# A change to a kernel

A Trainium2 kernel in raw Bass. Each change is traced through the code before it is run; then its result is given, and at the end why.

## The inputs

From the reference program:

~~~python
kernel_name = 'mk_seq_preln_d2_jaxref_r8_7814f9'
~~~

The reference program's inputs, by name, type and shape:

~~~text
L0_attn_x: float32 [8, 512, 128]
L0_attn_w: float32 [384, 128]
L0_attn_w_out: float32 [128, 128]
L0_ffn_router_w: float32 [8, 128]
L0_ffn_w1: float32 [8, 128, 512]
L0_ffn_b1: float32 [8, 512]
L0_ffn_w2: float32 [8, 512, 128]
L0_ffn_b2: float32 [8, 128]
L1_attn_w_attn: float32 [128, 144]
L1_attn_w_proj: float32 [128, 128]
L1_ffn_w_freq_real: float32 [128, 128]
L1_ffn_w_freq_imag: float32 [128, 128]
L1_ffn_bias: float32 [128]
~~~

## The kernel

This version passes the check below. Parts that the changes do not touch are left out, as marked.

~~~python
from contextlib import ExitStack
import concourse.bass as bass
from concourse import mybir
F32 = mybir.dt.float32
BF16 = mybir.dt.bfloat16
U32 = mybir.dt.uint32
I32 = mybir.dt.int32
ALU = mybir.AluOpType
ACT = mybir.ActivationFunctionType
AX = mybir.AxisListType
P = 128
HEADS = 16
# ... lines 13 to 16 left out
class Signal:
    START = 1
    def __init__(self, sem, per, step=1):
        self.sem, self.per, self.step = sem, per, step
    def at(self, turn, nth):
        return turn * (self.per * self.step) + (nth * self.step + self.START)
    def total(self, raised):
        return raised + self.START
def build(nc, x_in, w_qkv, w_out, router_w, w1, b1, w2, b2, w_attn, w_proj, wf_re, wf_im, f_bias,
          consts, out, layout):
    B, T, D = x_in.shape
    E, _, H = w1.shape
    NT = T // P
    L = D // HEADS
    CAP = max(1, int(T * 2.0 / E) + 1)
    HC = H // P
    SCALE = float(L) ** -0.5
    BE = B * E
# ... lines 35 to 37 left out
    NQ = HEADS // 4
    QB = 3
    with ExitStack() as ctx:
# ... lines 41 to 51 left out
        x_sb = sb("x_sb", [P, B, NT, D])
# ... lines 53 to 68 left out
        preset = sb("preset", [P, 16])
# ... lines 70 to 79 left out
        fb_sb = sb("fb_sb", [P, D])
# ... lines 81 to 86 left out
        st6 = sb("st6", [P, 2, NT, 6])
        mv = sb("mv", [P, B, NT, 2])
        sd = sb("sd", [P, B, NT])
        rstd = sb("rstd", [P, B, NT])
        shift1 = sb("shift1", [P, B, NT])
        xln = sb("xln", [P, NT, D])
# ... lines 93 to 112 left out
        s_shift = signal("ln1_shift")
# ... lines 114 to 122 left out
        def x_loads(sp, i):
            for b in range(i * B // 2, (i + 1) * B // 2):
                sp.dma_start(x_sb[:, b], x_in[b].rearrange("(k p) d -> p k d", p=P)).then_inc(s_x[i].sem, 16)
        def prep_sync(sp):
            x_loads(sp, 0)
            sp.dma_start(cst[:, :], consts).then_inc(s_c.sem, 16)
            x_loads(sp, 1)
# ... lines 130 to 133 left out
            ):
                sp.dma_start(dst, src).then_inc(s_we.sem, 16)
            sp.dma_start(b2rep[:, :, :], b2.rearrange("(a e) d -> a e d", a=1).broadcast_to([P, E, D])).then_inc(s_we.sem, 16)
        def prep_act(q):
            for dst, src in (
# ... lines 139 to 147 left out
                (fb_sb[:, :], f_bias.rearrange("(a d) -> a d", a=1).broadcast_to([P, D])),
# ... lines 149 to 173 left out
        def prep_dve(dve):
# ... lines 175 to 185 left out
            nc.vector.tensor_scalar(m_sb[:, :], bank[5][:, 0:D], 1.0 / D, None, ALU.mult).then_inc(s_prep_v.sem, 1)
# ... lines 187 to 192 left out
        def act_preset(act, func):
            n = next(preset_column)
            nc.scalar.activation(preset[:, n:n + 1], ident[:, 0:1], func)
        ln_ve, ln_sd, ln_rstd = signal("ln_var_eps"), signal("ln_std"), signal("ln_rstd")
        class LayerNorm:
            def __init__(self, tag, nth):
                self.nth = nth
                self.six = signal(f"{tag}_bn_stats")
                self.mv = signal(f"{tag}_mean_var")
# ... lines 202 to 208 stand in the diff
                    for k in range(NT):
                        ins = nc.vector.bn_stats(st6[:, r, k, :], x_sb[:, first + r, k, :])
                ins.then_inc(self.six.sem, 1)
# ... lines 212 to 218 stand in the diff
                self.dve_inverse(dve)
            def dve_var_eps(self, dve, turns):
                dve.wait_ge(self.mv.sem, self.mv.total(turns))
                nc.vector.tensor_scalar(sd[:, :, :], mv[:, :, :, 1], EPS, None, ALU.add).then_inc(self.ve.sem, 1)
            def dve_inverse(self, dve):
                dve.wait_ge(self.sd.sem, self.sd.total(self.nth))
                nc.vector.reciprocal(rstd[:, :, :], sd[:, :, :]).then_inc(self.rstd.sem, 1)
                dve.wait_ge(self.rstd.sem, self.rstd.total(self.nth))
            def act_std(self, act):
                act_preset(act, ACT.Sqrt)
                act.wait_ge(self.ve.sem, self.ve.total(self.nth))
                nc.scalar.activation(sd[:, :, :], sd[:, :, :], ACT.Sqrt).then_inc(self.sd.sem, 1)
        ln1, ln2, ln3, ln4 = (LayerNorm(f"ln{n}", n) for n in range(1, 5))
        A = lambda name, per=1: signal("lin_" + name, per)
        a_xln, a_xTp, a_xT = A("xln", NT), A("xT_psum"), A("xT")
# ... lines 234 to 267 left out
        def dve_lin_qsum(dve, b):
            dve.wait_ge(a_qe.sem, a_qe.at(b, 1))
            dve.wait_ge(a_den.sem, a_den.at(b, 0))
            nc.vector.tensor_reduce(qsum[:, :], by_head(qe[:, :, :]), AX.X, ALU.add).then_inc(a_qsum.sem, 1)
        def dve_lin_den(dve, b):
# ... lines 273 to 275 left out
            nc.vector.tensor_tensor(by_head(den[:, :, :]), psN[:, :].rearrange("p (kh l) -> p kh l", l=L),
                                    qsum[:, :].unsqueeze(2).broadcast_to([P, NT * HEADS, L]),
                                    ALU.mult).then_inc(a_den.sem, 1)
            dve.wait_ge(a_den.sem, a_den.at(b, 1))
            nc.vector.reciprocal(den[:, :, :], den[:, :, :]).then_inc(a_rden.sem, 1)
        def dve_lin_prod(dve, b, k):
# ... lines 282 to 284 left out
            nc.vector.tensor_tensor(
                prod[:, k % 2, :].rearrange("p (h m l) -> p h m l", l=L, m=L),
                wide[:, :].rearrange("p (h m l) -> p h m l", l=L, m=L),
                qs[:, k, :].rearrange("p (h l) -> p h l", l=L).unsqueeze(2).broadcast_to([P, HEADS, L, L]), ALU.mult).then_inc(a_prod.sem, 1)
        def dve_lin_reduce(dve, b, k):
# ... lines 290 to 292 left out
            nc.vector.tensor_reduce(
                y_in[:, k, :], prod[:, k % 2, :].rearrange("p (hm l) -> p hm l", l=L), AX.X, ALU.add).then_inc(a_red.sem, 1)
        def dve_lin_state(dve, b):
            dve.wait_ge(a_stp.sem, a_stp.at(b, 1))
            dve.wait_ge(a_yTp.sem, a_yTp.at(b, 0))
            nc.vector.tensor_tensor(state[:, :, :], psS[:, 0:(NT - 1) * D].rearrange("p (k d) -> p k d", d=D),
                                    blockdiag.unsqueeze(1).broadcast_to([P, NT - 1, D]), ALU.mult).then_inc(a_st.sem, 1)
        def dve_lin_residual(dve, b):
            dve.wait_ge(a_o.sem, a_o.at(b, 1))
            nc.vector.tensor_tensor(x_sb[:, b, :, :], x_sb[:, b, :, :],
                                    psN[:, :].rearrange("p (k d) -> p k d", d=D), ALU.add).then_inc(a_x.sem, 1)
        def dve_lin_logits(dve, b):
            dve.wait_ge(a_lgp.sem, a_lgp.at(b, 1))
            dve.wait_ge(a_lr.sem, a_lr.at(b, 1))
            nc.vector.tensor_tensor(lg[:, b], lg[:, b], psR.rearrange("p (k e) -> p k e", e=E), ALU.add).then_inc(a_lg.sem, 1)
        def dve_lin_stats(dve, b):
            dve.wait_ge(a_x.sem, a_x.at(b, 1))
            ln2.dve_sequences(dve, b)
# ... lines 311 to 346 left out
        def act_lin_xln(act, b):
            act.wait_ge(a_xTp.sem, a_xTp.at(b, 0))
            for k in range(NT):
                nc.scalar.activation(xln[:, k, :], x_sb[:, b, k, :], ACT.Identity, bias=shift1[:, b, k:k + 1],
                                     scale=rstd[:, b, k:k + 1]).then_inc(a_xln.sem, 1)
# ... lines 352 to 355 left out
        def act_lin_kx_qv(act, b, par, k, first=False):
            act.wait_ge(a_qkv.sem, a_qkv.at(b, k + 1))
            if k == 0 and not first:
# ... lines 359 to 363 left out
            nc.scalar.activation(kx[:, par, k, :], psq[:, 0:D], ACT.Exp, scale=SCALE).then_inc(a_kx.sem, 1)
            nc.scalar.activation(qv[:, par, k, :], psq[:, D:3 * D + E], ACT.Copy).then_inc(a_qv.sem, 1)
        def act_lin_qe(act, b):
            act.wait_ge(a_qc.sem, a_qc.at(b, 1))
            act.wait_ge(a_qs.sem, a_qs.at(b, 0))
            nc.scalar.activation(qe[:, :, :], q_sh[:, :, :], ACT.Exp, scale=SCALE).then_inc(a_qe.sem, 1)
# ... lines 370 to 389 left out
        def lin_act(act):
            act.wait_ge(s_shift.sem, s_shift.total(1))
            act_lin_xln(act, 0)
            act_lin_xT(act, 0)
            for k in range(NT):
                act_lin_kx_qv(act, 0, 0, k, first=True)
# ... lines 396 to 399 left out
            with nc.scalar.Fori(1, B // 2 - 1) as i:
# ... lines 401 to 405 left out
        def pool_lin_keys(pool, b, par):
            pool.wait_ge(a_kx.sem, a_kx.at(b, NT))
            waits_end(pool)
            nc.gpsimd.tensor_scalar(kx[:, par], kx[:, par], 1e-6, None, ALU.add).then_inc(a_kxe.sem, 1)
        def pool_lin_shift(pool, b, par):
# ... lines 411 to 413 left out
            nc.gpsimd.tensor_tensor(q_sh[:, :, :].rearrange("p k (h l) -> p k h l", l=L), queries(par),
                                    qmax[:, :].rearrange("p (k h) -> p k h", h=HEADS).unsqueeze(3)
                                    .broadcast_to([P, NT, HEADS, L]), ALU.subtract).then_inc(a_qc.sem, 1)
        def pool_lin_logits(pool, b, par):
            pool.wait_ge(a_qv.sem, a_qv.at(b, NT))
            waits_end(pool)
            nc.gpsimd.tensor_tensor(lg[:, b], qv[:, par, :, 2 * D:2 * D + E],
                                    sd[:, b, :].unsqueeze(2).broadcast_to([P, NT, E]), ALU.mult).then_inc(a_lr.sem, 1)
        def pool_lin_qs(pool, b):
# ... lines 423 to 425 left out
            nc.gpsimd.tensor_tensor(qs[:, :, :], qe[:, :, :], den[:, :, :], ALU.mult).then_inc(a_qs.sem, 1)
        def pool_lin_outer(pool, b, par, k, first=False):
# ... lines 428 to 431 left out
            elif not first:
                pool.wait_ge(a_cum.sem, a_cum.at(b - 1, NT + k - 1))
            shape = [P, HEADS, L, L]
            nc.gpsimd.tensor_tensor(
                kv[:, k % 2, :].rearrange("p (h m l) -> p h m l", l=L, m=L),
                kx[:, par, k, :].rearrange("p (h l) -> p h l", l=L).unsqueeze(2).broadcast_to(shape),
                values(par, k).rearrange("p (h m) -> p h m", m=L).unsqueeze(3).broadcast_to(shape),
                ALU.mult).then_inc(a_kv.sem, 1)
# ... lines 440 to 450 left out
        def lin_pool(pool):
# ... lines 452 to 454 left out
            pool_lin_outer(pool, 0, 0, 0, first=True)
            pool_lin_outer(pool, 0, 0, 1, first=True)
            with nc.gpsimd.Fori(0, B // 2 - 1) as i:
# ... lines 458 to 461 left out
        def pe_lin_xT(pe, b, first=False):
            pe.wait_ge(a_xln.sem, a_xln.at(b, NT))
            if not first:
                pe.wait_ge(a_qsT.sem, a_qsT.at(b - 1, 0))
            for k in range(NT):
                ins = nc.tensor.transpose(psT[:, k * P:(k + 1) * P], xln[:, k, :], ident)
# ... lines 468 to 476 left out
        def pe_lin_key_sums(pe, b, par, first=False):
            pe.wait_ge(a_kxe.sem, a_kxe.at(b, 1))
            if not first:
# ... lines 480 to 550 left out
        def lin_pe(pe):
            pe_lin_xT(pe, 0, first=True)
            for k in range(NT):
                pe_lin_qkv(pe, 0, k)
            pe_lin_key_sums(pe, 0, 0, first=True)
# ... lines 556 to 558 left out
            with nc.tensor.Fori(1, B // 2 - 1) as i:
# ... lines 560 to 566 left out
        r_xln = R("xln", NT)
# ... lines 568 to 587 left out
        first = scratch("first", [P, BE])
# ... lines 589 to 606 left out
        def route_dve(dve):
            nc.vector.scalar_tensor_tensor(out=shift1[:, :, :], in0=mv[:, :, :, 0], scalar=-1.0, in1=rstd[:, :, :],
                                           op0=ALU.mult, op1=ALU.mult).then_inc(s_shift.sem, 1)
            rows = lg[:, :, :, :].rearrange("p b k e -> p (b k) e")
            spread = lambda t: t.unsqueeze(2).broadcast_to([P, B * NT, E])
            dve.wait_ge(a_lg.sem, a_lg.total(B))
            nc.vector.tensor_tensor(rows, rows, spread(rstd[:, :, :].rearrange("p b k -> p (b k)")),
                                    ALU.mult).then_inc(r_soft.sem, 1)
# ... lines 615 to 617 left out
            nc.vector.tensor_tensor(rows, rows, spread(rmax[:, :]), ALU.subtract).then_inc(r_soft.sem, 1)
            dve.wait_ge(r_exp.sem, r_exp.total(1))
            nc.vector.tensor_reduce(rmax[:, :], rows, AX.X, ALU.add).then_inc(r_soft.sem, 1)
# ... lines 621 to 623 left out
            for j in range(NT // 2):
                nc.vector.tensor_tensor(sc[:, j].rearrange("p a b e -> p b a e"), lg[:, :, j::NT // 2, :],
                                        rmax[:, :].rearrange("p (b k) -> p b k", k=NT)[:, :, j::NT // 2].unsqueeze(3)
                                        .broadcast_to([P, B, 2, E]), ALU.mult).then_inc(r_soft.sem, 1)
# ... lines 628 to 641 left out
            for rows, take in ((slice(0, BE), slice(0, P)), (slice(BE, P), slice(P, 0, -1))):
                nc.vector.tensor_copy(lists[rows, 0, :], slot_v[rows, take])
                ins = nc.vector.tensor_scalar(lists[rows, 1, :], slot_t[rows, take], half_base[rows, :], None, ALU.add)
            ins.then_inc(r_row.sem, 1)
            nc.vector.tensor_copy(ends[:, :, 0], slot_v[:, 0:P + 1:P])
            nc.vector.tensor_scalar(ends[:, :, 1], slot_t[:, 0:P + 1:P], half_base[:, :], None, ALU.add).then_inc(r_row.sem, 1)
# ... lines 648 to 653 left out
            nc.vector.tensor_tensor(first[:, :], val_a, flat, ALU.is_ge).then_inc(r_merge.sem, 1)
            nc.vector.tensor_tensor(apart[:, :], row_a, row_f[:, :], ALU.subtract).then_inc(r_merge.sem, 1)
            dve.wait_ge(r_merge.sem, r_merge.total(4))
            nc.vector.tensor_tensor(apart[:, :], apart[:, :], first[:, :], ALU.mult).then_inc(r_merge.sem, 1)
            dve.wait_ge(r_merge.sem, r_merge.total(5))
            nc.vector.tensor_tensor(row_f[:, :], apart[:, :], row_f[:, :], ALU.add).then_inc(r_merge.sem, 1)
# ... lines 660 to 662 left out
            nc.vector.tensor_tensor(slot_tok[:, :], row_f[:, :], row_base, ALU.subtract).then_inc(r_slotT.sem, 1)
# ... lines 664 to 669 left out
            nc.vector.tensor_tensor(l_apart[:, :], at[:, 1:2], l_row[:, :], ALU.subtract).then_inc(r_lmerge.sem, 1)
            dve.wait_ge(r_lmerge.sem, r_lmerge.total(4))
            nc.vector.tensor_tensor(last_v[:, :], last_v[:, :], at[:, 0:1], ALU.max).then_inc(r_lmerge.sem, 1)
            nc.vector.tensor_tensor(l_apart[:, :], l_apart[:, :], l_first[:, :], ALU.mult).then_inc(r_lmerge.sem, 1)
            dve.wait_ge(r_lmerge.sem, r_lmerge.total(6))
            nc.vector.tensor_tensor(l_row[:, :], l_apart[:, :], l_row[:, :], ALU.add).then_inc(r_lmerge.sem, 1)
            dve.wait_ge(r_lmerge.sem, r_lmerge.total(7))
            nc.vector.tensor_copy(last_u[:, :], l_row[:, :]).then_inc(r_lastu.sem, 1)
            nc.vector.tensor_tensor(last_t[:, :], l_row[:, :], half_base[0:BE, :], ALU.subtract).then_inc(r_lmerge.sem, 1)
# ... lines 679 to 682 left out
            nc.vector.tensor_scalar(rest_l[:, :], tokens_f[0:BE, :], last_t[:, 0:1], last_v[:, 0:1],
                                    ALU.is_equal, ALU.mult).then_inc(r_last.sem, 1)
# ... lines 685 to 687 left out
        def act_route_xln(act, b, k):
            nc.scalar.activation(rx[:, b, k, :], x_sb[:, b, k, :], ACT.Identity, bias=shift1[:, b, k:k + 1],
                                 scale=rstd[:, b, k:k + 1]).then_inc(r_xln.sem, 1)
        def route_act(act):
            act_preset(act, ACT.Exp)
            act.wait_ge(s_shift.sem, s_shift.total(2))
# ... lines 694 to 696 left out
            nc.scalar.activation(lg[:, :, :, :], lg[:, :, :, :], ACT.Exp).then_inc(r_exp.sem, 1)
# ... lines 698 to 700 left out
            act_preset(act, ACT.Gelu)
# ... lines 702 to 715 left out
        def route_sync(sp):
            for b in range(B):
                sp.wait_ge(r_xln.sem, r_xln.total((b + 1) * NT))
                sp.dma_start(of_sequence(xln_dram, b), rx[:, b]).then_inc(r_xd, 16)
# ... lines 720 to 725 stand in the diff
        m_g = [[count(f"gathered_{par}{half}") for half in range(2)] for par in range(2)]
        m_xgp, m_xg, m_hp, m_h = count("xT_psum"), count("xT"), count("hidden_psum"), count("hidden")
        m_yp, m_y, m_pl = count("y_psum"), count("y_gated"), count("places")
        m_full, m_taken, m_restp = count("side_bank_filled"), count("side_bank_emptied"), count("rest_psum")
        m_sc = {b: count(f"scattered_{b}") for b in BY_DMA}
        m_back = {b: count(f"x_back_{b}") for b in BY_DMA}
        m_done = count("x_updated")
# ... lines 733 to 742 left out
        place = scratch("place", [P, len(BY_PE), T])
        psX, psH, psYe = (bank[0], bank[1]), (wide[:, 0:512], wide[:, 512:1024], bank[5]), (bank[2], bank[7])
        side = bank[6]
        rest_bank = (bank[0], bank[1], bank[5], wide[:, 0:512], wide[:, 512:1024])
        PHASES = 2 * E
        LAST_XT, LAST_HIDDEN, LAST_OUTPUT, LAST_T, REST = 0, 1, 2, 3, 4
        fill_no = {}
        def note_fill(key):
            fill_no[key] = len(fill_no) + 1
        for e in range(E):
            for b in BY_PE if e else ():
                note_fill(("scatter", e - 1, b))
            if e in (LAST_XT, LAST_HIDDEN, LAST_OUTPUT, LAST_T):
                note_fill(("last", e))
            for b in BY_PE if e == REST else ():
                note_fill(("rest", b))
        for b in BY_PE:
            note_fill(("scatter", E - 1, b))
        def moe_sync(sp):
            for b in BY_DMA:
                sp.wait_ge(a_x.sem, a_x.total(B))
                sp.dma_start(of_sequence(x_dram, b), x_sb[:, b]).then_inc(m_xw, 16)
            for b in BY_DMA:
                sp.wait_ge(m_sc[b], 16 * E)
                sp.dma_start(x_sb[:, b], of_sequence(x_dram, b)).then_inc(m_back[b], 16)
# ... lines 768 to 771 left out
        def pool_moe_scatter(pool, e, b):
            if e:
                pool.wait_ge(m_sc[b], 16 * e)
            nc.gpsimd.indirect_dma_start(
                out=x_dram, out_offset=bass.IndirectOffsetOnAxis(ap=row_u[:, b * E + e:b * E + e + 1], axis=0),
                in_=yg[:, e % 2, b, :], in_offset=None, compute_op=ALU.add).then_inc(m_sc[b], 16)
# ... lines 778 to 783 left out
        def moe_pool(pool):
# ... lines 785 to 792 left out
            pool.wait_ge(m_xw, 16 * len(BY_DMA))
            for p in range(PHASES):
# ... lines 795 to 798 left out
                for b in range(half * G, half * G + G):
                    if b in BY_DMA:
# ... lines 801 to 804 left out
        def dve_moe_gated(dve, e, half):
# ... lines 806 to 809 left out
            if e >= 2:
                for b in seqs:
                    if b in BY_DMA:
                        dve.wait_ge(m_sc[b], 16 * (e - 1))
                    else:
                        dve.wait_ge(m_full, fill_no["scatter", e - 2, b])
            seqs = slice(seqs[0], seqs[-1] + 1)
            nc.vector.tensor_tensor(yg[:, e % 2, seqs, :], psYe[half][:, :].rearrange("p (b d) -> p b d", d=D),
                                    b2rep[:, e, :].unsqueeze(1).broadcast_to([P, G, D]), ALU.add).then_inc(m_yb, 1)
            dve.wait_ge(m_yb, 2 * e + half + 1)
            nc.vector.tensor_tensor(yg[:, e % 2, seqs, :], yg[:, e % 2, seqs, :],
                                    gate[:, seqs, e].unsqueeze(2).broadcast_to([P, G, D]), ALU.mult).then_inc(m_y, 1)
        def dve_moe_place(dve, e, j):
            b = BY_PE[j]
            if e == 0:
                dve.wait_ge(r_slotT.sem, r_slotT.total(3))
            else:
                dve.wait_ge(m_full, fill_no["scatter", e - 1, b])
            nc.vector.tensor_scalar(place[:, j, :], tokens_f[:, :], slot_tok[:, b * E + e:b * E + e + 1],
                                    None, ALU.is_equal).then_inc(m_pl, 1)
        def dve_moe_add(dve, key, b):
            dve.wait_ge(m_full, fill_no[key])
            nc.vector.tensor_tensor(x_sb[:, b], x_sb[:, b], side[:, :].rearrange("p (k d) -> p k d", d=D),
                                    ALU.add).then_inc(m_taken, 1)
        def dve_moe_last(dve, stage_no):
            by_seq = seqmask[0:BE, :].unsqueeze(2).broadcast_to([BE, B, D])
            dve.wait_ge(m_full, fill_no["last", stage_no])
            if stage_no == LAST_XT:
                nc.vector.tensor_copy(xlT[:, :], side[:, 0:BE]).then_inc(m_taken, 1)
            elif stage_no == LAST_HIDDEN:
                nc.vector.tensor_tensor(
                    hl_in[:, :, :, :].rearrange("p e c b -> p (e c) b"),
                    side[:, 0:E * HC * B].rearrange("p (n b) -> p n b", b=B),
                    b1T[:, :].unsqueeze(2).broadcast_to([P, E * HC, B]), ALU.add).then_inc(m_taken, 1)
            elif stage_no == LAST_OUTPUT:
                nc.vector.tensor_tensor(ylT[:, :, :].rearrange("p b e -> p e b"),
                                        side[:, 0:BE].rearrange("p (e b) -> p e b", b=B),
                                        b2T[:, :].unsqueeze(2).broadcast_to([P, E, B]), ALU.add).then_inc(m_taken, 1)
# ... lines 848 to 853 stand in the diff
            for p in range(PHASES):
                e, half = divmod(p, 2)
                if p + 2 < PHASES:
                    dve_moe_xT(dve, e + 1, half)
                if half == 0 and e:
                    for b in BY_PE:
                        dve_moe_add(dve, ("scatter", e - 1, b), b)
                if half == 1:
                    for j in range(len(BY_PE)):
                        dve_moe_place(dve, e, j)
                    if ("last", e) in fill_no:
                        dve_moe_last(dve, e)
# ... lines 866 to 885 stand in the diff
                for c in range(HC):
                    act.wait_ge(m_hp, HC * q + c + 1)
                    if q >= 2:
                        act.wait_ge(m_yp, q - 1)
                    nc.scalar.activation(hT[:, half, c, :], psH[(HC * q + c) % 3], ACT.Gelu,
                                         bias=b1T[:, e * HC + c:e * HC + c + 1]).then_inc(m_h, 1)
                    if q == 2 * LAST_HIDDEN + 3 and c == 0:
                        act.wait_ge(m_taken, fill_no["last", LAST_HIDDEN])
# ... lines 894 to 919 left out
        def pe_moe_scatter(pe, e, b):
            pe.wait_ge(m_y, 2 * e + b // G + 1)
            pe.wait_ge(m_pl, len(BY_PE) * e + BY_PE.index(b) + 1)
            pe.wait_ge(m_taken, fill_no["scatter", e, b] - 1)
            for k in range(NT):
                ins = nc.tensor.matmul(side[:, k * D:(k + 1) * D], place[:, BY_PE.index(b), k * P:(k + 1) * P],
                                       yg[:, e % 2, b, :], start=True, stop=True)
            ins.then_inc(m_full, 1)
        def pe_moe_last(pe, stage_no, i):
            if fill_no["last", stage_no] > 1:
                pe.wait_ge(m_taken, fill_no["last", stage_no] - 1)
# ... lines 931 to 956 left out
        def pe_moe_rest_of_dma(pe, j):
# ... lines 958 to 961 left out
            pe_moe_rest(pe, BY_DMA[j], rest_bank[j]).then_inc(m_restp, 1)
        def pe_moe_side(pe, e, half, i):
            if half == 0 and e and i:
                pe_moe_scatter(pe, e - 1, BY_PE[i - 1])
            if half == 1 and ("last", e) in fill_no:
                pe_moe_last(pe, e, i)
            if half == 1 and e == REST and i:
                if i == 1:
                    pe.wait_ge(r_last.sem, r_last.total(1))
                b = BY_PE[i - 1]
                pe.wait_ge(m_taken, fill_no["rest", b] - 1)
# ... lines 973 to 976 left out
        def moe_pe(pe):
# ... lines 978 to 992 left out
            for b in BY_PE:
                pe_moe_scatter(pe, E - 1, b)
        Q = lambda name, per=1, step=1: signal("mqa_" + name, per, step)
        q_init = Q("buffers_set")
        q_xln, q_xTp, q_xT, q_qp = Q("xln", NT), Q("xT_psum"), Q("xT"), Q("q_psum")
# ... lines 998 to 1002 left out
        f_c, f_xln, f_xTp, f_xT, f_yp, f_b, f_x, f_out = (
            F("centered"), F("xln"), F("xT_psum"), F("xT"), F("y_psum"), F("biased"), F("x_updated"), F("stored", 1, 16))
# ... lines 1005 to 1009 left out
        NM = len(max_units)
        PER_QUAD = NM // NQ
# ... lines 1012 to 1037 left out
        fx = scratch("fx", [P, 2, NT, D])
# ... lines 1039 to 1042 left out
        psA, psM2, psE, psO = bank[0], (bank[1], bank[2]), (wide, wide2), bank[7]
# ... lines 1044 to 1055 left out
        for s in (*range(SHIFT_STEP, STEPS), *range(SHIFT_STEP)):
# ... lines 1057 to 1059 left out
            for spot in PLACES:
                n = 0 if spot not in spots else IN_STEP[s] // len(spots) + (spots.index(spot) < IN_STEP[s] % len(spots))
# ... lines 1062 to 1072 left out
        AFTER_TAIL = max_in[RESIDUAL_STEP, "A"].start
        LAST_BEFORE_XT = max(u for u in range(AFTER_TAIL) if unit_bank[u] == 0)
        IN_LAST_TURN = B - 1
        SQRT_STEP = RESIDUAL_STEP + 1
# ... lines 1077 to 1107 stand in the diff
            if j >= 2:
                act.wait_ge(f_yp.sem, f_yp.at(j - 2, 1))
            nc.scalar.activation(fxT[:, j % 2, :], psFT[:, :], ACT.Copy).then_inc(f_xT.sem, 1)
        def pe_filter_xT(pe, j):
# ... lines 1112 to 1114 left out
            for k in range(NT):
                ins = nc.tensor.transpose(psFT[:, k * P:(k + 1) * P], fx[:, j % 2, k, :], ident)
            ins.then_inc(f_xTp.sem, 1)
        def pe_filter_product(pe, j):
            pe.wait_ge(f_xT.sem, f_xT.at(j, 1))
            if j == IN_LAST_TURN:
                pe.wait_ge(q_x.sem, q_x.at(j, 1))
            elif j >= 2:
                pe.wait_ge(f_x.sem, f_x.at(j - 2, 1))
            else:
                pe.wait_ge(q_x.sem, q_x.at(B - 2, 1))
            for k in range(NT):
                ins = nc.tensor.matmul(psFY[j % 2][:, k * D:(k + 1) * D], fxT[:, j % 2, k * P:(k + 1) * P], m_sb[:, :],
                                       start=True, stop=True)
            ins.then_inc(f_yp.sem, 1)
        def fill_k_slots(ops, n):
            return ops(kx3[:, :, :, n, :], kp[:, n].unsqueeze(2).broadcast_to([P, NT, PARTS, L]))
        def split(dve, sig, b, whole, rest, parts, ops=range(2 * PARTS - 1)):
            for n in ops:
# ... lines 1134 to 1138 left out
                else:
                    nc.vector.tensor_tensor(rest, whole if n == 1 else rest, part, ALU.subtract).then_inc(sig.sem, 1)
        def dve_k_parts(dve, b, ops=range(5)):
            dve.wait_ge(q_kv.sem, q_kv.at(b, 1))
            dve.wait_ge(q_kx.sem, q_kx.at(b, 0))
            split(dve, q_kpart, b, kv2[:, :, 0:L], k_rest[:, :, :], [kp[:, n] for n in range(PARTS)], ops)
        def dve_k_slots(dve, b):
            dve.wait_ge(q_kpart.sem, q_kpart.at(b, 5))
            dve.wait_ge(q_kTp.sem, q_kTp.at(b, 0))
            for n in range(PARTS):
                fill_k_slots(nc.vector.tensor_copy, n).then_inc(q_kx.sem, 1)
        def dve_q_parts(dve, b, ops=range(1, 5)):
            split(dve, q_qpart, b, psA[:, :], q_rest[:, :], [qp[:, n] for n in range(PARTS)], ops)
# ... lines 1152 to 1161 left out
        def dve_max(dve, b, units, bank_of):
            for n in units:
                k, h, nh = max_units[n]
                w = P * (k + 1)
                if n == 0:
                    dve.wait_ge(q_mpart.sem, q_mpart.at(b, 0))
                dve.wait_ge(q_smp.sem, q_smp.at(b, n + 1))
                if n >= 4:
                    dve.wait_ge(q_mx.sem, q_mx.at(b, n - 3))
                elif b:
                    dve.wait_ge(q_mx.sem, q_mx.at(b - 1, NM - 3 + n))
                for hh in range(nh):
                    at = slice(hh * w, hh * w + w)
                    ins = nc.vector.tensor_tensor_reduce(
                        out=masked[:, n % 4, at], in0=bank_of(n)[:, at], in1=mask_qk[:, T - w:T], scale=1.0, scalar=LEAST,
                        op0=ALU.add, op1=ALU.max, accum_out=mx[:, k, h + hh:h + hh + 1])
                ins.then_inc(q_mx.sem, 1)
        bank_in_turn = lambda n: bank[unit_bank[n]]
        bank_at_start = lambda n: psM4[n % len(psM4)]
        def dve_shift(dve, b):
            dve.wait_ge(q_mx.sem, q_mx.at(b, NM))
            nc.vector.tensor_scalar(mx[:, :, :], mx[:, :, :], -1.0, None, ALU.mult).then_inc(q_neg.sem, 1)
# ... lines 1184 to 1190 left out
        def dve_divide(dve, b, k):
            dve.wait_ge(q_oTp.sem, q_oTp.at(b, k + 1))
            ps = psM2[k % 2][:, :].rearrange("p (h c) -> p h c", c=32)
            nc.vector.reciprocal(rd[:, k % 2, :], ps[:, :, L]).then_inc(q_rd.sem, 1)
            dve.wait_ge(q_rd.sem, q_rd.at(b, k + 1))
            dve.wait_ge(q_yTp.sem, q_yTp.at(b, 0))
            nc.vector.tensor_tensor(y2[:, k, :].rearrange("p (h l) -> p h l", l=L), ps[:, :, 0:L],
                                    rd[:, k % 2, :].unsqueeze(2).broadcast_to([P, HEADS, L]),
# ... lines 1199 to 1209 stand in the diff
                    if tail and s == RESIDUAL_STEP and place == "C":
                        dve_residual(dve, b - 1)
                    if middle and s == SHIFT_STEP and place == "A":
                        dve_shift(dve, b + 1)
                    if middle and s == SHIFT_STEP + 1 and place == "A":
                        dve_shift_T(dve, b + 1)
                    if middle and s < SHIFT_STEP:
                        dve_max(dve, b + 1, max_in[s, place], bank_in_turn)
                    elif front and s >= SHIFT_STEP:
                        dve_max(dve, b + 2, max_in[s, place], bank_in_turn)
# ... lines 1220 to 1225 left out
                        dve_stats(dve, b - 1)
                    if front and s in Q_SPLIT_STEPS and place in "AC":
                        dve_q_parts(dve, b + 2, (2 * Q_SPLIT_STEPS.index(s) + "AC".index(place) + 1,))
                    if front and s == K_SPLIT_STEP:
# ... lines 1230 to 1253 stand in the diff
            dve_max(dve, 0, range(2 * PER_QUAD, NM), bank_at_start)
            dve_shift(dve, 0)
            dve_shift_T(dve, 0)
# ... lines 1257 to 1264 stand in the diff
                dve_filter_residual(dve, j - 2)
                dve_filter_xln(dve, j)
            for j in range(IN_LAST_TURN - 2, IN_LAST_TURN):
                dve_filter_residual(dve, j)
            for k in range(NT):
                dve_divide(dve, B - 1, k)
# ... lines 1271 to 1278 stand in the diff
            pool.wait_ge(q_p.sem, q_p.at(b, n + 1))
            waits_end(pool)
            nc.gpsimd.affine_select(out=pexp[:, n % 4, :, 0:P], in_=pexp[:, n % 4, :, 0:P],
                                    pattern=[[0, 2], [1, P]], compare_op=ALU.is_ge, fill=0.0, base=0,
                                    channel_multiplier=-1).then_inc(q_pc.sem, 1)
        def mqa_pool(pool):
            with nc.gpsimd.Fori(0, B) as b:
                for n in range(NX):
                    pool_causal(pool, b, n)
# ... lines 1288 to 1294 stand in the diff
            act.wait_ge(q_kvp.sem, q_kvp.at(b, 0))
            nc.scalar.activation(xT[:, :], psA[:, :], ACT.Copy).then_inc(q_xT.sem, 1)
        def act_q_first_part(act, b):
# ... lines 1298 to 1312 left out
        def act_exp(act, b, step, halves=(0, 1)):
            w = T - P * (step % NT)
            for n in (2 * step + half for half in halves):
                act.wait_ge(q_sp.sem, q_sp.at(b, n + 1))
                act.wait_ge(q_av.sem, q_av.at(b, step - 1 if b or step else 0))
                nc.scalar.activation(pexp[:, n % 4, :, 0:w],
                                     psE[n % 2][:, :].rearrange("p (h t) -> p h t", h=2)[:, :, 0:w],
                                     ACT.Exp, scale=SCALE).then_inc(q_p.sem, 1)
# ... lines 1321 to 1324 left out
        def act_yT(act, b):
            act.wait_ge(q_yTp.sem, q_yTp.at(b, 1))
            act.wait_ge(q_prp.sem, q_prp.at(b, 0))
            nc.scalar.activation(y2T[:, :], psM2[0][:, :], ACT.Copy).then_inc(q_yT.sem, 1)
        def act_turn(act, b, tail=True, front=True):
            for s in range(STEPS):
# ... lines 1331 to 1334 left out
                        act_exp(act, b, s + 1, (half,))
                    elif b + 1 < B:
                        act_exp(act, b + 1, 0, (half,))
# ... lines 1338 to 1344 stand in the diff
                if front and s in XLN_STEPS:
                    i = XLN_STEPS.index(s)
                    act_xln(act, b + 2, (2 * i, 2 * i + 1))
# ... lines 1348 to 1350 left out
                    act_q_first_part(act, b + 2)
                if front and s == KV_STEP:
                    act_kv(act, b + 2)
# ... lines 1354 to 1362 stand in the diff
            act.wait_ge(s_zero.sem, s_zero.total(2))
# ... lines 1364 to 1380 stand in the diff
                sp.wait_ge(q_sp.sem, q_sp.at(b - QB, NX))
            for n in range(PARTS):
                sp.wait_ge(q_qpart.sem, q_qpart.at(b, 2 * n + 1))
                for j in range(PARTS):
                    row = (n * PARTS + j) * L
                    sp.dma_start(qT[row:row + L, b % QB, :, :], qp[:, n, :]).then_inc(q_row.sem, 16)
        def sp_shift_rows(sp, b):
            sp.wait_ge(q_mT.sem, q_mT.at(b, 1))
            sp.dma_start(qT[QR:QR + PARTS, b % QB, :, :], mT[:, :]).then_inc(q_mrow.sem, 16)
        def mqa_sync(sp):
            sp.wait_ge(s_zero.sem, s_zero.total(2))
            for b in range(2):
                sp_q_rows(sp, b)
            sp_shift_rows(sp, 0)
            for b in range(B - 1):
                if b + 2 < B:
                    sp_q_rows(sp, b + 2)
                sp_shift_rows(sp, b + 1)
        def pe_xT(pe, b, first=False):
            pe.wait_ge(q_xln.sem, q_xln.at(b, NT))
            if not first:
# ... lines 1402 to 1404 left out
            for k in range(NT):
                ins = nc.tensor.transpose(psA[:, k * P:(k + 1) * P], xln[:, k, :], ident)
# ... lines 1407 to 1490 left out
        def pe_back(pe, b, k):
# ... lines 1492 to 1494 left out
            elif b == B - 1:
                pe.wait_ge(f_x.sem, f_x.at(IN_LAST_TURN - 1 - k, 1))
# ... lines 1497 to 1499 left out
            for qd in range(NQ):
                ins = nc.tensor.transpose(psM2[k % 2][:, qd * P:(qd + 1) * P], oT[:, qd, k * P:(k + 1) * P], ident)
            ins.then_inc(q_oTp.sem, 1)
        def pe_yT(pe, b):
            pe.wait_ge(q_y.sem, q_y.at(b, NT))
            for k in range(NT):
                ins = nc.tensor.transpose(psM2[0][:, k * P:(k + 1) * P], y2[:, k, :], ident)
            ins.then_inc(q_yTp.sem, 1)
        def pe_project(pe, b):
            pe.wait_ge(q_yT.sem, q_yT.at(b, 1))
            for k in range(NT):
                ins = nc.tensor.matmul(psM2[1][:, k * D:(k + 1) * D], y2T[:, k * P:(k + 1) * P], wp_sb[:, :],
                                       start=True, stop=True)
            ins.then_inc(q_prp.sem, 1)
        def pe_turn(pe, b, tail=True, middle=True, front=True):
            for s in range(STEPS):
                for place in PLACES:
                    if place in "AB":
                        half = "AB".index(place)
# ... lines 1519 to 1542 left out
                    if front and (s, place) == (Q_STEP, "B"):
                        pe_q(pe, b + 2)
                    if front and (s, place) == (KV_STEP, "B"):
                        pe_kv(pe, b + 2)
# ... lines 1547 to 1552 stand in the diff
            pe_kT(pe, 0)
# ... lines 1554 to 1559 stand in the diff
            pe_kT(pe, 1)
            pe_max_at_start(pe, range(3 * PER_QUAD, NM))
            pe_shift(pe, 0, True)
            pe_max(pe, 1, range(AHEAD), True)
# ... lines 1564 to 1566 left out
            pe_filter_product(pe, IN_LAST_TURN - 1)
            for k in range(NT):
                pe_back(pe, B - 1, k)
            pe_yT(pe, B - 1)
            pe_project(pe, B - 1)
# ... lines 1572 to 1580 stand in the diff
        def _(sp):
            prep_sync(sp)
            sp.wait_ge(s_started, ALL)
            route_sync(sp)
            moe_sync(sp)
            mqa_sync(sp)
            filter_sync(sp)
        @block.scalar
        def _(act):
# ... lines 1590 to 1592 left out
            ln1.act_std(act)
            act_preset(act, ACT.Exp)
            lin_act(act)
            act.wait_ge(s_started, ALL)
# ... lines 1597 to 1604 stand in the diff
            prep_pe(pe)
            lin_pe(pe)
            pe.wait_ge(s_started, ALL)
# ... lines 1608 to 1611 left out
        def _(dve):
# ... lines 1613 to 1615 left out
            for i in range(B // 2):
                if i % 2 == 0:
                    dve.wait_ge(s_x[i // 2].sem, s_x[i // 2].total(16 * B // 2))
                ln1.dve_sequences(dve, i, 2)
            ln1.dve_var_eps(dve, B // 2)
            prep_dve(dve)
            ln1.dve_inverse(dve)
            nc.vector.scalar_tensor_tensor(out=shift1[:, :, :], in0=mv[:, :, :, 0], scalar=-1.0, in1=rstd[:, :, :],
                                           op0=ALU.mult, op1=ALU.mult).then_inc(s_shift.sem, 1)
            lin_dve(dve)
            dve.wait_ge(s_started, ALL)
# ... lines 1627 to 1633 stand in the diff
            start_signals(pool)
            lin_pool(pool)
            route_pool(pool)
            moe_pool(pool)
            mqa_pool(pool)
def constants():
# ... lines 1640 to 1643 left out
    parts = {
# ... lines 1645 to 1653 left out
        "row_base": np.broadcast_to(512.0 * (np.arange(64) // 8)[None, :], (P, 64)),
# ... lines 1655 to 1658 left out
    layout, at = {}, 0
# ... lines 1660 to 1683 left out
~~~

## The check

Each version is built for the chip and then run in the instruction-level simulator with its race detector on. The run must end, and the outputs must be finite and agree with the reference within bounds. A version can fail by a data race, a semaphore race, a deadlock, NaN or inf, wrong values, a read of memory that it has not written, or a refusal by the build. The simulator fills memory that was never written with NaN and refuses most reads of bytes that still belong to an earlier tile.

## Change 1, to the kernel above

~~~diff
--- before.py
+++ after.py
@@ -202,7 +202,7 @@
                 self.ve, self.sd, self.rstd = ln_ve, ln_sd, ln_rstd
             def dve_sequences(self, dve, i, n=1):
                 self.dve_sequences_of(dve, i, n * i, n)
-            def dve_sequences_of(self, dve, i, first, n=1):
+            def dve_sequences_of(self, dve, i, first, n=1, to=None):
                 dve.wait_ge(self.mv.sem, self.mv.at(i, 0))
                 waits_end(dve)
                 for r in range(n):
@@ -212,7 +212,7 @@
                 dve.wait_ge(self.six.sem, self.six.at(i, 1))
                 for r in range(n):
                     for k in range(NT):
-                        ins = nc.vector.bn_aggr(mv[:, first + r, k, :], st6[:, r, k, :])
+                        ins = nc.vector.bn_aggr(mv[:, first + r if to is None else to, k, :], st6[:, r, k, :])
                 ins.then_inc(self.mv.sem, 1)
             def dve_rstd(self, dve):
                 self.dve_var_eps(dve, B)
@@ -720,6 +720,7 @@
         G = B // 2
         BY_PE = (5, 6, 7)
         BY_DMA = tuple(b for b in range(B) if b not in BY_PE)
+        SEQ = BY_PE + BY_DMA
         count = lambda name: ctx.enter_context(nc.semaphore("moe_" + name))
         m_lg, m_lx, m_lh, m_yb = count("last_gathered"), count("last_xT"), count("last_hidden"), count("biased")
         m_xw = count("x_in_dram")
@@ -848,6 +849,18 @@
             else:
                 nc.vector.tensor_tensor(rest_r[0:BE, :, :], side[0:BE, 0:D].unsqueeze(1).broadcast_to([BE, B, D]),
                                         by_seq, ALU.mult).then_inc(m_taken, 1)
+        def dve_moe_add_rest(dve, b):
+            j = BY_DMA.index(b)
+            dve.wait_ge(m_back[b], 16)
+            dve.wait_ge(m_restp, j + 1)
+            nc.vector.tensor_tensor(x_sb[:, b], x_sb[:, b], rest_bank[j].rearrange("p (k d) -> p k d", d=D),
+                                    ALU.add).then_inc(m_done, 1)
+        def dve_moe_stats(dve, n):
+            if SEQ[n] in BY_PE:
+                dve.wait_ge(m_taken, fill_no["scatter", E - 1, SEQ[n]])
+            else:
+                dve.wait_ge(m_done, BY_DMA.index(SEQ[n]) + 1)
+            ln3.dve_sequences_of(dve, n, SEQ[n], to=n)
         def moe_dve(dve):
             dve_moe_xT(dve, 0, 0)
             dve_moe_xT(dve, 0, 1)
@@ -866,20 +879,6 @@
                     for b in BY_PE if e == REST else ():
                         dve_moe_add(dve, ("rest", b), b)
                 dve_moe_gated(dve, e, half)
-            for b in BY_PE:
-                dve_moe_add(dve, ("scatter", E - 1, b), b)
-            order = BY_PE + BY_DMA
-            for n, b in enumerate(order):
-                if b in BY_PE:
-                    dve.wait_ge(m_taken, fill_no["scatter", E - 1, b])
-                else:
-                    j = BY_DMA.index(b)
-                    dve.wait_ge(m_back[b], 16)
-                    dve.wait_ge(m_restp, j + 1)
-                    nc.vector.tensor_tensor(x_sb[:, b], x_sb[:, b], rest_bank[j].rearrange("p (k d) -> p k d", d=D),
-                                            ALU.add).then_inc(m_done, 1)
-                    dve.wait_ge(m_done, j + 1)
-                ln3.dve_sequences_of(dve, n, b)
         def moe_act(act):
             for q in range(PHASES):
                 e, half = divmod(q, 2)
@@ -1077,31 +1076,33 @@
         FILTER_AT = {s: j for j, s in enumerate((6, 7, 9, 10, 12, 13, 15))}
         assert len(FILTER_AT) == IN_LAST_TURN
         psFT, psFY = bank[0], (bank[1], bank[2])
-        def dve_var_eps(dve, lo, hi):
-            dve.wait_ge(ln4.mv.sem, ln4.mv.total(hi))
-            dve.wait_ge(q_xln.sem, q_xln.at(B, 0))
+        def dve_var_eps(dve, norm, lo, hi):
+            dve.wait_ge(norm.mv.sem, norm.mv.total(hi))
+            if norm is ln4:
+                dve.wait_ge(q_xln.sem, q_xln.at(B, 0))
             nc.vector.tensor_scalar(sd[:, lo:hi, :], mv[:, lo:hi, :, 1], EPS, None, ALU.add).then_inc(ln_ve.sem, 1)
         def dve_inverse(dve, lo, hi, nth):
             dve.wait_ge(ln_sd.sem, ln_sd.total(nth))
             nc.vector.reciprocal(rstd[:, lo:hi, :], sd[:, lo:hi, :]).then_inc(ln_rstd.sem, 1)
             dve.wait_ge(ln_rstd.sem, ln_rstd.total(nth))
-        def act_std(act, lo, hi, nth):
-            act_preset(act, ACT.Sqrt)
+        def act_std(act, lo, hi, nth, preset=True):
+            if preset:
+                act_preset(act, ACT.Sqrt)
             act.wait_ge(ln_ve.sem, ln_ve.total(nth))
             nc.scalar.activation(sd[:, lo:hi, :], sd[:, lo:hi, :], ACT.Sqrt).then_inc(ln_sd.sem, 1)
         def dve_filter_xln(dve, j):
             if j >= 2:
                 dve.wait_ge(f_xTp.sem, f_xTp.at(j - 2, 1))
             token = lambda a: a.unsqueeze(2).broadcast_to([P, NT, D])
-            nc.vector.tensor_tensor(fx[:, j % 2], x_sb[:, j], token(mv[:, j, :, 0]), ALU.subtract).then_inc(f_c.sem, 1)
+            nc.vector.tensor_tensor(fx[:, j % 2], x_sb[:, SEQ[j]], token(mv[:, j, :, 0]), ALU.subtract).then_inc(f_c.sem, 1)
             dve.wait_ge(f_c.sem, f_c.at(j, 1))
             nc.vector.tensor_tensor(fx[:, j % 2], fx[:, j % 2], token(rstd[:, j, :]), ALU.mult).then_inc(f_xln.sem, 1)
-            nc.vector.tensor_tensor(x_sb[:, j], x_sb[:, j], fb_sb[:, :].unsqueeze(1).broadcast_to([P, NT, D]),
+            nc.vector.tensor_tensor(x_sb[:, SEQ[j]], x_sb[:, SEQ[j]], fb_sb[:, :].unsqueeze(1).broadcast_to([P, NT, D]),
                                     ALU.add).then_inc(f_b.sem, 1)
         def dve_filter_residual(dve, j):
             dve.wait_ge(f_yp.sem, f_yp.at(j, 1))
             dve.wait_ge(f_b.sem, f_b.at(j, 1))
-            nc.vector.tensor_tensor(x_sb[:, j], x_sb[:, j], psFY[j % 2][:, :].rearrange("p (k d) -> p k d", d=D),
+            nc.vector.tensor_tensor(x_sb[:, SEQ[j]], x_sb[:, SEQ[j]], psFY[j % 2][:, :].rearrange("p (k d) -> p k d", d=D),
                                     ALU.add).then_inc(f_x.sem, 1)
         def act_filter_xT(act, j):
             act.wait_ge(f_xTp.sem, f_xTp.at(j, 1))
@@ -1199,11 +1200,11 @@
                                     ALU.mult).then_inc(q_y.sem, 1)
         def dve_residual(dve, b):
             dve.wait_ge(q_prp.sem, q_prp.at(b, 1))
-            nc.vector.tensor_tensor(x_sb[:, b], x_sb[:, b], psM2[1][:, :].rearrange("p (k d) -> p k d", d=D),
+            nc.vector.tensor_tensor(x_sb[:, SEQ[b]], x_sb[:, SEQ[b]], psM2[1][:, :].rearrange("p (k d) -> p k d", d=D),
                                     ALU.add).then_inc(q_x.sem, 1)
         def dve_stats(dve, b):
             dve.wait_ge(q_x.sem, q_x.at(b, 1))
-            ln4.dve_sequences(dve, b)
+            ln4.dve_sequences_of(dve, b, SEQ[b], to=b)
         def dve_turn(dve, b, tail=True, middle=True, front=True):
             for s in range(STEPS):
                 for place in PLACES:
@@ -1230,24 +1231,45 @@
                         dve_k_parts(dve, b + 2, {"A": (0,), "B": (1,), "C": (2, 3), "D": (4,)}[place])
                 if front and s == SLOT_STEP:
                     dve_k_slots(dve, b + 2)
+        def dve_ln3_shift(dve, lo, hi):
+            nc.vector.scalar_tensor_tensor(out=shift1[:, lo:hi, :], in0=mv[:, lo:hi, :, 0], scalar=-1.0, in1=rstd[:, lo:hi, :],
+                                           op0=ALU.mult, op1=ALU.mult).then_inc(s_shift.sem, 1)
         def mqa_dve(dve):
-            nc.vector.scalar_tensor_tensor(out=shift1[:, :, :], in0=mv[:, :, :, 0], scalar=-1.0, in1=rstd[:, :, :],
-                                           op0=ALU.mult, op1=ALU.mult).then_inc(s_shift.sem, 1)
+            last_scatter = lambda b: ("scatter", E - 1, b)
+            for n in range(2):
+                dve_moe_add(dve, last_scatter(SEQ[n]), SEQ[n])
+                dve_moe_stats(dve, n)
+            dve_var_eps(dve, ln3, 0, 2)
+            dve_moe_add_rest(dve, SEQ[3])
+            dve_inverse(dve, 0, 2, 3)
+            dve_ln3_shift(dve, 0, 2)
             nc.vector.tensor_copy(wq2[:, :].rearrange("p (l h) -> p l h", l=L),
                                   wa_sb[:, 0:D].rearrange("p (h l) -> p l h", l=L)).then_inc(q_init.sem, 1)
+            dve_moe_add(dve, last_scatter(SEQ[2]), SEQ[2])
+            dve_moe_stats(dve, 2)
+            dve_moe_stats(dve, 3)
+            dve_moe_add_rest(dve, SEQ[4])
+            dve_moe_stats(dve, 4)
+            dve_q_parts(dve, 0)
             nc.vector.memset(mask_qk[:, 0:T - P], 0.0)
             nc.vector.tensor_copy(mask_qk[:, T - P:T], causal_qk).then_inc(q_init.sem, 1)
             nc.vector.memset(vx[:, :, :, :], 0.0)
             nc.vector.tensor_copy(kTe[64:P, :, :], shift_rows[64:P, :].unsqueeze(2).broadcast_to([64, 2, T])).then_inc(q_init.sem, 1)
+            dve_k_parts(dve, 0)
+            dve_k_slots(dve, 0)
             dve.wait_ge(q_init.sem, q_init.total(3))
             nc.vector.memset(vx[:, :, :, L:L + 1], 1.0).then_inc(q_init.sem, 1)
             dve.wait_ge(q_init.sem, q_init.total(4))
-            dve_q_parts(dve, 0)
-            dve_k_parts(dve, 0)
-            dve_k_slots(dve, 0)
             dve_v(dve, 0, 0)
+            for n in range(5, B):
+                dve_moe_add_rest(dve, SEQ[n])
+                dve_moe_stats(dve, n)
+            dve_var_eps(dve, ln3, 2, B)
             dve_kTe(dve, 0, 0)
-            dve_max(dve, 0, range(2 * PER_QUAD), bank_at_start)
+            dve_max(dve, 0, range(PER_QUAD), bank_at_start)
+            dve_inverse(dve, 2, B, 4)
+            dve_ln3_shift(dve, 2, B)
+            dve_max(dve, 0, range(PER_QUAD, 2 * PER_QUAD), bank_at_start)
             dve_q_parts(dve, 1)
             dve_k_parts(dve, 1)
             dve_k_slots(dve, 1)
@@ -1257,8 +1279,8 @@
             dve_max(dve, 1, range(AHEAD), bank_in_turn)
             for b in range(B):
                 dve_turn(dve, b, tail=b > 0, middle=b + 1 < B, front=b + 2 < B)
-            dve_var_eps(dve, 0, IN_LAST_TURN)
-            dve_inverse(dve, 0, IN_LAST_TURN, 4)
+            dve_var_eps(dve, ln4, 0, IN_LAST_TURN)
+            dve_inverse(dve, 0, IN_LAST_TURN, 5)
             for j in range(2):
                 dve_filter_xln(dve, j)
             for j in range(2, IN_LAST_TURN):
@@ -1271,8 +1293,8 @@
             dve_residual(dve, B - 1)
             dve_stats(dve, B - 1)
             dve.wait_ge(q_x.sem, q_x.total(B))
-            dve_var_eps(dve, B - 1, B)
-            dve_inverse(dve, B - 1, B, 5)
+            dve_var_eps(dve, ln4, B - 1, B)
+            dve_inverse(dve, B - 1, B, 6)
             dve_filter_xln(dve, B - 1)
             dve_filter_residual(dve, B - 1)
         def pool_causal(pool, b, n):
@@ -1288,7 +1310,7 @@
         def act_xln(act, b, tiles=range(NT)):
             act.wait_ge(q_xTp.sem, q_xTp.at(b, 0))
             for k in tiles:
-                nc.scalar.activation(xln[:, k, :], x_sb[:, b, k, :], ACT.Identity, bias=shift1[:, b, k:k + 1],
+                nc.scalar.activation(xln[:, k, :], x_sb[:, SEQ[b], k, :], ACT.Identity, bias=shift1[:, b, k:k + 1],
                                      scale=rstd[:, b, k:k + 1]).then_inc(q_xln.sem, 1)
         def act_xT(act, b):
             act.wait_ge(q_xTp.sem, q_xTp.at(b, 1))
@@ -1338,7 +1360,7 @@
                 if tail and s == YT_STEP:
                     act_yT(act, b - 1)
                 if b == B - 1 and s == SQRT_STEP:
-                    act_std(act, 0, IN_LAST_TURN, 4)
+                    act_std(act, 0, IN_LAST_TURN, 5)
                     act_preset(act, ACT.Exp)
                 if b == B - 1 and s in FILTER_AT:
                     act_filter_xT(act, FILTER_AT[s])
@@ -1354,9 +1376,12 @@
                 if front and s == KT_STEP:
                     act_kT(act, b + 2, b % 2)
         def mqa_act(act):
+            act_std(act, 0, 2, 3)
             act.wait_ge(s_shift.sem, s_shift.total(3))
             act_xln(act, 0)
             act_xT(act, 0)
+            for b in BY_DMA:
+                act.wait_ge(m_back[b], 16)
             act_q_first_part(act, 0)
             act_xln(act, 1)
             act_kv(act, 0)
@@ -1364,17 +1389,20 @@
             for b in range(2):
                 if b:
                     act_kv(act, 1)
+                    act_std(act, 2, B, 4, preset=False)
+                    act_preset(act, ACT.Exp)
                 act.wait_ge(q_kTp.sem, q_kTp.at(b, 1))
                 nc.scalar.activation(kTm[0:QR, b, :], psA[:, :].bitcast(BF16)[0:QR, 0:T], ACT.Copy).then_inc(q_kTm.sem, 1)
                 if b == 0:
                     act_xT(act, 1)
                     act_q_first_part(act, 1)
+            act.wait_ge(s_shift.sem, s_shift.total(4))
             act_exp(act, 0, 0)
             for b in range(B):
                 act_turn(act, b, tail=b > 0, front=b + 2 < B)
             act_quad(act, B - 1, NQ - 1)
             act_yT(act, B - 1)
-            act_std(act, B - 1, B, 5)
+            act_std(act, B - 1, B, 6)
             act_filter_xT(act, B - 1)
         def sp_q_rows(sp, b):
             if b >= QB:
@@ -1547,6 +1575,7 @@
                     if front and (s, place) == (KT_STEP, "B"):
                         pe_kT(pe, b + 2)
         def mqa_pe(pe):
+            pe.wait_ge(m_done, 1)
             pe_xT(pe, 0, first=True)
             pe_q(pe, 0)
             pe_kv(pe, 0)
@@ -1554,6 +1583,7 @@
             pe.wait_ge(q_init.sem, q_init.total(4))
             pe_xT(pe, 1, first=True)
             pe_q(pe, 1)
+            pe.wait_ge(m_done, len(BY_DMA))
             pe_max_at_start(pe, range(2 * PER_QUAD))
             pe_kv(pe, 1)
             pe_max_at_start(pe, range(2 * PER_QUAD, 3 * PER_QUAD))
@@ -1572,9 +1602,9 @@
             pe_filter_xT(pe, B - 1)
             pe_filter_product(pe, B - 1)
         def filter_sync(sp):
-            with nc.sync.Fori(0, B) as i:
-                sp.wait_ge(f_x.sem, f_x.at(i, 1))
-                sp.dma_start(out[i].rearrange("(k p) d -> p k d", p=P), x_sb[:, i]).then_inc(f_out.sem, 16)
+            for j in range(B):
+                sp.wait_ge(f_x.sem, f_x.at(j, 1))
+                sp.dma_start(out[SEQ[j]].rearrange("(k p) d -> p k d", p=P), x_sb[:, SEQ[j]]).then_inc(f_out.sem, 16)
             sp.wait_ge(f_out.sem, f_out.total(16 * B))
         block = ctx.enter_context(nc.Block())
         @block.sync
@@ -1597,8 +1627,6 @@
             ln2.act_std(act)
             route_act(act)
             moe_act(act)
-            ln3.act_std(act)
-            act_preset(act, ACT.Exp)
             mqa_act(act)
         @block.tensor
         def _(pe):
@@ -1627,7 +1655,6 @@
             ln2.dve_rstd(dve)
             route_dve(dve)
             moe_dve(dve)
-            ln3.dve_rstd(dve)
             mqa_dve(dve)
         @block.gpsimd
         def _(pool):
~~~

### Trace

1. The diff in order.
 - `dve_sequences_of` gains `to`, the `mv` index.
 - `SEQ = BY_PE + BY_DMA` is (5,6,7,0,1,2,3,4).
 - `moe_dve` loses its tail. It becomes `dve_moe_add_rest` (`m_back`, `m_restp`, `m_done`) and `dve_moe_stats`.
 - `dve_var_eps` takes `norm`, and `act_std` takes `preset`.
 - Filter, residual, stats, `act_xln` and the output stores index `x_sb` by `SEQ`, and `mv`, `rstd`, `shift1` by position.
 - `mqa_dve` interleaves LN3 in two parts, 0:2 and 2:B, with attention setup. `dve_max` of unit range `2 * PER_QUAD` is split around `dve_inverse(dve, 2, B, 4)`.
 - `mqa_act` gains two `act_std` calls, waits on `m_back`, and a wait for `s_shift.total(4)`.
 - `mqa_pe` gains waits on `m_done`.
 - `filter_sync` becomes a Python loop.
 - The old LN3 calls go, and LN4 uses numbers 5 and 6.

2. Sizes. BY_DMA holds 0..4, so B=8. `psM2[1][:, k * D:(k + 1) * D]` over NT fills one 512-column bank as [k d], and `row_base` uses 512 rows a sequence. With P=128 this gives T=512, NT=4, D=128. HEADS=16, so NQ=4.

3. Indices. Does a position meet a sequence number wrongly? For n=0, `ln3.dve_sequences_of(dve, 0, 5, to=0)` reads `x_sb[:, 5]` and writes `mv[:, 0]`. `act_xln(0)` reads `x_sb[:, SEQ[0]]` with `shift1[:, 0]`. For n=3 the sequence is 0 and position 3 is used, and for n=7 sequence 4. The filter reads `x_sb[:, SEQ[j]]` with `mv[:, j]`, and the store writes `out[SEQ[j]]`. All agree.

4. Counts. `ln3.mv.total(2)` is 3, reached from 1 after stats 0 and 1; `total(8)` is 9 after all eight. `ln_ve` is raised once each by LN1 and LN2, twice by LN3 and twice by LN4, matching 3, 4, 5, 6. `s_shift` rises to totals 3 and 4 in the two halves. `m_done` starts at 0 and rises for j=0..4 in SEQ order, so `m_done >= 1` covers `rest_bank[0]`, which is bank 0 = `psA`. Presets: two removed, two added, so the columns are unchanged.

5. Early start. Can attention overwrite banks that still hold a rest sum? PE waits `m_done >= 1` before `pe_xT(0)` into `psA`, and `m_done >= 5` before the max units. The ACT waits on every `m_back[b]` stand before `act_q_first_part(0)`, so the DMA scatters have read `yg` by then. The home of `wq2` is left out, so an overlap there is not decidable.

6. First half of LN3. DVE adds and measures 5 and 6, raises `ln_ve` to total(3), and does the rest add of sequence 0. ACT does `act_std(act, 0, 2, 3)`, then DVE passes `dve_inverse(dve, 0, 2, 3)` and raises shift total(3). Nothing ACT needs before that square root comes from a later DVE line. This half runs.

7. Second half: who supplies `ln_sd.total(4)`? Only `act_std(act, 2, B, 4, preset=False)`. On ACT it stands in the `b == 1` trip, after `act_kv(act, 1)`. The body of `act_kv` is left out, but it evacuates the k/v product of sequence position 1, so it cannot finish before `pe_kv(pe, 1)` has produced it. The Trainium skill's ScalarE queue is strict FIFO, so the square root cannot overtake it.

8. Where is `pe_kv(pe, 1)` on PE? The order is `pe_q(pe, 1)`, `pe.wait_ge(m_done, len(BY_DMA))`, `pe_max_at_start(pe, range(2 * PER_QUAD))`, `pe_kv(pe, 1)`. All units of the first two quads come before it. The skill's TensorE page keeps MATMULs in program order, so `pe_kv` does not overtake them.

9. How many units is that? A unit is `(k, h, nh)` with `w = P * (k + 1)`, and its `nh` heads lie side by side in one bank of 512 fp32, so nh*w <= 512. For k=0..3, w is 128, 256, 384, 512 and nh is at most 4, 2, 1, 1. Sixteen heads need at least 4+8+16+16 = 44 units. So PER_QUAD is at least 11, and PE must fill units 0..21 before `pe_kv(1)`.

10. How far can PE get? DVE runs `dve_max(dve, 0, range(PER_QUAD), bank_at_start)`, units 0..10, and then meets `dve_inverse(dve, 2, B, 4)`, whose first line is `dve.wait_ge(ln_sd.sem, ln_sd.total(nth))`, value 5. Units 11..21 are read only by the next DVE line but two. The ring `psM4[n % len(psM4)]` gives the bank; the skill's PSUM page has eight banks a partition. With DVE at unit 10, the 11 units 11..21 would have to be held unread in distinct banks. At most eight exist. If the ring is four long, as the name suggests, PE stops at unit 15, waiting for the DVE read of unit 11.

11. Could PE skip that wait? The body of `pe_max_at_start` is left out. The original ran the same ring race-free with DVE consuming `range(2 * PER_QUAD)` straight through, so reuse of a bank has to be held by `q_mx`. Without such a wait the earlier version would overwrite unread scores.

12. The loop closes. DVE at `dve_inverse(2, B, 4)` waits for ACT's second square root. ACT waits in `act_kv(1)` for `pe_kv(1)`. PE, ahead of `pe_kv(1)`, waits for DVE to read units from 11 on. Those reads stand behind the DVE wait. Past the start value of 1, no other engine raises `ln_sd`, `q_kvp` or `q_mx`. The removed version had its LN3 inverse before all max units, so it had no such edge.

13. Remaining places. `act.wait_ge(s_shift.sem, s_shift.total(4))` before `act_exp(0, 0)` would be met after the inverse, but is never reached. The `filter_sync` waits are the same values as in the loop it replaces. The tail, LN4 at 5 and 6, is consistent.

14. Weighing. The indices, counts and early bank reuse that can be decided close. The three-engine cycle at LN3's second half does not depend on timing, since it follows from program order and the bank count. The unseen home of `wq2` is a weaker doubt. The forecast is a hang in attention's start, with DVE on `ln_sd`, ACT on the k/v product and PE on a max bank.

Verdict before the run: it deadlocks (chance of passing: 4 in 100).

### Result

The version deadlocked.

~~~text
DeadlockException: Deadlock detected!
simulate(): machine quiescent with 7 timeline(s) still parked — deadlock:
  Core 0: ACT waits for PE, PE waits for DVE, DVE waits for ACT.
  The program has branches, so an instruction said to be still to come may never run.
  Core 0: ACT is stuck at I-867 (EventSemaphore, just before kernel.py:1328): mqa_kv_psum (Sem204) is 2 and must be >= 3. PE I-3580 (Matmult, kernel.py:1444) would add 1, but comes 17 instructions after I-3550, where PE is stuck; 6 more instructions would add to it.
  Core 0: PE is stuck at I-3550 (EventSemaphore, just before kernel.py:1460): mqa_max (Sem223) is 12 and must be >= 13. DVE I-11267 (ISA, kernel.py:1176) would add 1, but comes 10 instructions after I-8441, where DVE is stuck; 340 more instructions would add to it.
  Core 0: DVE is stuck at I-8441 (Reciprocal, kernel.py:1086): ln_std (Sem113) is 4 and must be >= 5. ACT I-870 (Activation, kernel.py:1092) would add 1, but comes 2 instructions after I-867, where ACT is stuck; 2 more instructions would add to it.
  Core 0: SP is stuck at I-119 (DMACopy, kernel.py:1414): mqa_q_parts (Sem207) is 7 and must be >= 9. ACT I-926 (Activation, kernel.py:1323) would add 1, but comes 39 instructions after I-867, where ACT is stuck; 33 more instructions would add to it.
  Core 0: PL is stuck at I-11040 (EventSemaphore, just before kernel.py:1303): mqa_exp (Sem230) is 1 and must be >= 2. ACT I-877 (Activation, kernel.py:1340) would add 1, but comes 7 instructions after I-867, where ACT is stuck; 255 more instructions would add to it.
~~~

## Trying a fix

Step 12 found this cycle: ACT in `act_kv(act, 1)` on `mqa_kv_psum`, PE on `mqa_max` (12 of 13, unit 11 unread), DVE on `ln_std` (4 of 5). The repair must put the second square root ahead of ACT's wait for PE; that keeps DVE's split of `dve_max`.

~~~diff
--- before.py
+++ after.py
@@ -1389,7 +1389,7 @@
             for b in range(2):
                 if b:
-                    act_kv(act, 1)
                     act_std(act, 2, B, 4, preset=False)
                     act_preset(act, ACT.Exp)
+                    act_kv(act, 1)
                 act.wait_ge(q_kTp.sem, q_kTp.at(b, 1))
                 nc.scalar.activation(kTm[0:QR, b, :], psA[:, :].bitcast(BF16)[0:QR, 0:T], ACT.Copy).then_inc(q_kTm.sem, 1)
~~~

The square root now needs only `ln_ve`, which DVE raises before the `dve_inverse` where it was stuck. ACT had already reached the `b == 1` trip, so nothing before it is missing. Then DVE reads unit 11, PE reaches `pe_kv(pe, 1)` and ACT goes on. All counts and preset columns stay equal. The remaining risk is a race or wrong value later in attention that the hang hid, possibly in left-out lines; it weighs moderately. Chance of passing: 84 in 100.

The patched version passed the check.

The run confirms that the order on ACT was the fault: with the square root ahead of `act_kv(act, 1)` the check passes, and no race or wrong value showed behind the hang. It was not run on a chip. The patch cures the cycle and keeps both halves of `dve_max`. The "must" of the try was too strong: moving `dve_inverse(dve, 2, B, 4)` behind both `dve_max` halves and `dve_q_parts(dve, 1)` would also break this cycle, since DVE would then read units 11 to 21 and raise the `q_qpart` count that `pe_kv(pe, 1)` waits for before it waits for ACT. That was not tested.

## Why change 1 failed

The deciding rule comes from the code and the message: each wait holds its own stream, and every instruction named as able to supply an awaited value comes later in a stream that is itself held. Before the change, `ln3.act_std(act)` and `ln3.dve_rstd(dve)` stood ahead of all attention work, so no max unit lay between them. The cycle follows from program order and the semaphore waits, so a chip would hang too (not run).

The trace in hindsight. Step 12 decided it, and steps 7 to 10 supply the edges. The bound in step 9, "PER_QUAD is at least 11", is met exactly: 12 minus the start value 1 gives 11 units read.

Steps 7 and 11 rested on the unprinted bodies of `act_kv` and `pe_max_at_start`. The message settles both, with the waits on `mqa_kv_psum` and `mqa_max`. The four-long ring in step 10 was a guess from a name. PE's wait for the twelfth read fits it, but the ring length stays unprinted.

The doubt over the home of `wq2` in step 5 was not settled by the deadlock. The patched version keeps that early copy and passed, so the check finds no fault there.

To carry over. When a step that goes from one engine to another and back is moved, follow the whole round trip. Check that the instruction which raises the awaited value does not stand, directly or through other engines, behind work that its waiter does only after the wait. Here the ACT square root stood behind a PE product that needed bank reads which DVE makes only after waiting for that square root.
